# A change to a kernel

A Trainium2 kernel in raw Bass. Each change is traced through the code before it is run; then its result is given, and at the end why.

## The inputs

From the reference program:

~~~python
kernel_name = 'mk_xattn_ffn_d2_seqx_r8_9bba06'
~~~

The reference program's inputs, by name, type and shape:

~~~text
x: float32 [64, 128, 128]
ctx_1024: float32 [64, 120, 128]
mask_Bx1xSxS2_if1: int32 [64, 1, 128, 120]
L0_xattn_Wk: float32 [128, 128]
L0_xattn_Wv: float32 [128, 128]
L0_xattn_bv: float32 [128]
L0_xattn_Wq: float32 [128, 128]
L0_xattn_bq: float32 [128]
L0_xattn_Wo: float32 [128, 128]
L0_xattn_bo: float32 [128]
L0_ffn_Wq: float32 [4, 128, 128]
L0_ffn_bq: float32 [4, 128]
L0_ffn_Wk: float32 [4, 128, 128]
L0_ffn_bk: float32 [4, 128]
L0_ffn_Wv: float32 [4, 128, 128]
L0_ffn_bv: float32 [4, 128]
L0_ffn_Wg1: float32 [128, 128]
L0_ffn_bg1: float32 [128]
L0_ffn_Wg2: float32 [128, 4]
L0_ffn_bg2: float32 [4]
L0_ffn_Wo: float32 [128, 128]
L0_ffn_bo: float32 [128]
L1_xattn_Wq: float32 [128, 128]
L1_xattn_bq: float32 [128]
L1_xattn_Wk: float32 [128, 128]
L1_xattn_bk: float32 [128]
L1_xattn_Wv: float32 [128, 128]
L1_xattn_bv: float32 [128]
L1_xattn_Wo: float32 [128, 128]
L1_xattn_bo: float32 [128]
L1_ffn_router_w: float32 [8, 128]
L1_ffn_w1: float32 [8, 256, 128]
L1_ffn_b1: float32 [8, 256]
L1_ffn_w2: float32 [8, 128, 256]
L1_ffn_b2: float32 [8, 128]
~~~

## The kernel

This version passes the check below. Parts that the changes do not touch are left out, as marked.

~~~python
from contextlib import ExitStack
import numpy as np
import concourse.bass as bass
from concourse import mybir
ALU = mybir.AluOpType
ACT = mybir.ActivationFunctionType
AX_X = mybir.AxisListType.X
F32 = mybir.dt.float32
BF16 = mybir.dt.bfloat16
I32 = mybir.dt.int32
P = 128
GROUP = 4
HEADS = 16
DH = P // HEADS
# ... lines 15 to 20 left out
UNITS = 2 * GROUP
LATER = UNITS + 2
STEPS = LATER + UNITS + 7
QUADS = HEADS // 4
PARTS = (0, 64, 96)
def build(nc, d):
    B, TOK, C = d["x"].shape
    KEYS = d["ctx"].shape[1]
    E0 = d["ffn_bg2"].shape[1]
    E1, HID = d["moe_b1"].shape[1] , d["moe_b1"].shape[2] * P
    FC = HID // P
# ... lines 32 to 34 left out
    def sb(name, shape, dt=F32):
        return ctx.enter_context(nc.sbuf_tensor(name, shape, dt))
    def sem(name, per_group=0):
        s = ctx.enter_context(nc.semaphore(name))
        per[name] = per_group
        due[name] = s
        return s
    due = {}
    def at(g, name, n):
        return g * per[name] + n
    with ctx:
        ident = sb("ident", [P, P])
# ... lines 47 to 64 left out
        xb_w = sb("xb_w", [P, 4, P])
        xb_b = sb("xb_b", [P, 3])
# ... lines 67 to 70 left out
        mo_b2 = sb("mo_b2", [P, P])
# ... lines 72 to 81 left out
        mzT = sb("mzT", [P, GROUP, P])
# ... lines 83 to 89 left out
        xn = [sb(f"xn{i}", [P, GROUP, P]) for i in range(3)]
        XT = sb("XT", [P, GROUP, P])
# ... lines 92 to 118 left out
        wgt = sb("wgt", [P, GROUP, E1])
        qg = sb("qg", [P, GROUP, QUADS, P])
        km = [sb(f"km{i}", [P, GROUP, 4, P]) for i in range(2)]
        vz = [sb(f"vz{i}", [P, GROUP, HEADS, VW]) for i in range(2)]
        kb_c = sb("kb_c", [P, 4])
        kb_b = sb("kb_b", [P, GROUP, 4])
# ... lines 125 to 131 stand in the diff
        oa = sb("oa", [P, 2, P])
        ew0 = sb("ew0", [P, GROUP, HEADS])
        ew = sb("ew", [P, GROUP, HEADS])
# ... lines 135 to 139 left out
        ct32 = sb("ct32", [P, GROUP, P])
        hid = [sb(f"hid{i}", [P, GROUP * P]) for i in range(2)]
        hsc = [sb(f"hsc{i}", [P, GROUP * P]) for i in range(2)]
        psS = [ctx.enter_context(nc.psum_tensor(f"psS{i}", [P, 2, 512], F32)) for i in range(2)]
        psT = ctx.enter_context(nc.psum_tensor("psT", [P, 2, 512], F32))
        psO = ctx.enter_context(nc.psum_tensor("psO", [P, 512], F32))
        psX = ctx.enter_context(nc.psum_tensor("psX", [P, 512], F32))
        def four(t):
            return t[:, :].rearrange("p (b c) -> p b c", b=GROUP)
        consts = sem("consts")
# ... lines 150 to 159 left out
        mtp = sem("mtp", 1)
        mts = sem("mts", 1)
# ... lines 162 to 168 left out
        lb_n = sem("lb_n", 2 * GROUP)
# ... lines 170 to 173 left out
        xcp = sem("xcp", GROUP)
        xcs = sem("xcs", GROUP)
# ... lines 176 to 206 left out
        qc_p = sem("qc_p", GROUP)
        kc_p = sem("kc_p", 1)
        vc_p = sem("vc_p", 1)
        qc_s = sem("qc_s", GROUP)
        kc_s = sem("kc_s", 4)
        vc_s = sem("vc_s", 2)
        s_p = sem("s_p", 2 * UNITS)
        nm_s = sem("nm_s", 2 * UNITS)
        nf_s = sem("nf_s", UNITS)
        sd_s = sem("sd_s", 2 * UNITS)
        pt_p = sem("pt_p", 2 * UNITS)
        pt_s = sem("pt_s", 2 * UNITS)
        pr_s = sem("pr_s", 2 * UNITS)
        pv_p = sem("pv_p", 2 * UNITS)
        oa_s = sem("oa_s", 2 * GROUP)
# ... lines 222 to 224 left out
        os_s = sem("os_s", 2 * GROUP)
        or_s = sem("or_s", 2 * GROUP)
        at_s = sem("at_s", 2 * GROUP)
# ... lines 228 to 237 stand in the diff
        hs_s = sem("hs_s", E1 * FC)
        y_p = sem("y_p", E1 * FC)
        y_s = sem("y_s", GROUP)
        block = ctx.enter_context(nc.Block())
        LOADS = [(ident, "ident"), (identb, "identb"), (sel, "sel"), (gmask, "gmask"), (rmask, "rmask"), (tri, "tri"),
                 (xa_w, "xa_w"), (xa_b, "xa_b"), (bvrep, "bvrep"), (brow, "brow"), (ff_w, "ff_w"),
# ... lines 244 to 252 stand in the diff
                src = d[name]
                if name in ("ff_bg2", "brow"):
                    sp.dma_start(tile[:], src.partition_broadcast(P)).then_inc(consts, 16)
# ... lines 256 to 262 stand in the diff
            sp.dma_start(X[0][:], rows("x", 0)).then_inc(x_in, 16)
            sp.dma_start(ctx_in[0:KEYS, :, :], rows("ctx", 0)).then_inc(c_in, 16)
            sp.dma_start(msk_in[:], rows("mask", 0)).then_inc(m_in, 16)
            with sp.Fori(1, NG) as g:
                sp.wait_ge(ctp, at(g - 1, "ctp", 1))
                sp.dma_start(ctx_in[0:KEYS, :, :], rows("ctx", g * GROUP)).then_inc(c_in, 16)
                sp.wait_ge(mzs, at(g - 1, "mzs", 1))
                sp.dma_start(msk_in[:], rows("mask", g * GROUP)).then_inc(m_in, 16)
                sp.wait_ge(xa_new, at(g - 1, "xa_new", GROUP))
                sp.dma_start(X[0][:], rows("x", g * GROUP)).then_inc(x_in, 16)
                sp.wait_ge(y_s, at(g - 1, "y_s", GROUP))
                sp.dma_start(rows("out", g * GROUP - GROUP), X[4][:]).then_inc(x_out, 16)
            sp.wait_ge(y_s, at(NG - 1, "y_s", GROUP))
            sp.dma_start(rows("out", (NG - 1) * GROUP), X[4][:]).then_inc(x_out, 16)
            sp.wait_ge(x_out, 16 + 16 * NG)
        @block.gpsimd
        def _(gp):
            nc.gpsimd.memset(mo_b2[:], 0.0).then_inc(fills, 1)
            for v in vz:
                nc.gpsimd.memset(v[:], 0.0).then_inc(fills, 1)
            nc.gpsimd.memset(mr[:], 0.0).then_inc(fills, 1)
# ... lines 284 to 291 left out
            gp.wait_ge(consts, ALL_CONSTS)
# ... lines 293 to 334 left out
        def _(act):
            act.wait_ge(consts, ALL_CONSTS)
            act.wait_ge(fills, FILLS)
            act.wait_ge(fold_p, 2)
            nc.scalar.activation(wvo[:], psX[:, 0:P], ACT.Copy).then_inc(fold_s, 1)
# ... lines 340 to 342 left out
            def hidden(g, first, end):
                if g is None:
                    return
                for n in range(first, end):
                    act.wait_ge(h_p, at(g, "h_p", n + 1))
                    if n >= 2:
                        act.wait_ge(hs_s, at(g, "hs_s", n - 1))
                    nc.scalar.activation(hid[n % 2][:], psS[n % 2][:, 0, :], ACT.Gelu,
                                         bias=mo_b1[:, n // FC, n % FC:n % FC + 1]).then_inc(h_s, 1)
            def v_copy(w, src, nk, done):
                src = src[0:nk, :].rearrange("p (n u r) -> p n u r", u=2, r=DH)
                dst = vz[w][0:nk].rearrange("p b (m u) w -> p (b m) u w", u=2)
                for u in range(2):
                    nc.scalar.activation(dst[:, :, u, 16 * u:16 * u + DH], src[:, :, u, :],
                                         ACT.Copy).then_inc(done, 1)
            def k_copy_c(g, first, end):
                for r in range(first, end):
                    nc.scalar.activation(km[1][:, :, r, 0:KEYS], four(psX)[:, :, 0:KEYS], ACT.Identity,
# ... lines 361 to 370 stand in the diff
                        i = w * UNITS + n
                        if 2 <= n < UNITS + 2:
                            act.wait_ge(pt_p, at(g, "pt_p", i - 1))
                            if i >= 4:
                                act.wait_ge(pv_p, at(g, "pv_p", i - 3))
                            nc.scalar.activation(pt[n % 2][0:nk], psT[0:nk].rearrange(
                                "p a (h t) -> p (a h) t", t=P), ACT.Copy).then_inc(pt_s, 1)
                        if n % 2 == 0 and 4 <= n < UNITS + 4:
                            act.wait_ge(pv_p, at(g, "pv_p", i - 2))
                            nc.scalar.activation(oa[:], psO[:, 0:2 * P].rearrange(
                                "p (a t) -> p a t", a=2), ACT.Copy).then_inc(oa_s, 1)
                    for w in range(2):
                        n = s - w * LATER
                        if 0 <= n < UNITS:
                            probabilities(g, w, n)
                        if n % 2 == 0 and 6 <= n < UNITS + 6:
                            transposed_out(g, w, n // 2 - 3)
                    if nxt is not None:
                        branch_a(nxt, s)
            def branch_a(a, s):
                if s == 18:
                    act.wait_ge(ctp, at(a, "ctp", 1))
                    nc.scalar.activation(CT[:, :, 0:KEYS], four(psS[0][:, 0, :])[:, :, 0:KEYS],
                                         ACT.Copy).then_inc(cts, 1)
                if s == 19:
                    act.wait_ge(ka_p, at(a, "ka_p", 1))
                    nc.scalar.activation(ka[:, :, 0:KEYS], four(psS[1][:, 0, :])[:, :, 0:KEYS],
                                         ACT.Copy).then_inc(ka_s, 1)
                    act.wait_ge(xtp, at(a, "xtp", 1))
                    nc.scalar.activation(XT[:], four(psS[0][:, 1, :]), ACT.Copy).then_inc(xts, 1)
                    act.wait_ge(va_p, at(a, "va_p", 1))
                    nc.scalar.activation(va[0:KEYS], four(psS[1][:, 1, :])[0:KEYS], ACT.Copy).then_inc(va_s, 1)
                if s == 21:
                    act.wait_ge(nma_s, at(a, "nma_s", 1))
                    for b in range(GROUP):
                        nc.scalar.activation(pa[:, b, 0:KEYS], psS[1][:, 0, b * P:b * P + KEYS], ACT.Exp,
                                             bias=nma[:, b:b + 1], accum_out=dena[:, b:b + 1]).then_inc(pa_s, 1)
                if s == 22:
                    act.wait_ge(pta_p, at(a, "pta_p", 1))
                    nc.scalar.activation(pta[0:KEYS], four(psS[0][:, 1, :])[0:KEYS], ACT.Copy).then_inc(pta_s, 1)
            def probabilities(g, w, n):
                i = w * UNITS + n
                nk = (TOK, KEYS)[w]
# ... lines 414 to 419 left out
                for r in range(4):
                    h = n % 2 * HALF + 4 + r
                    nc.scalar.activation(pr[n % 2][:, 4 + r, 0:nk], psS[n % 2][:, 1, r * nk:(r + 1) * nk],
                                         ACT.Exp, bias=nm[:, n // 2, h:h + 1])
                act.wait_ge(sd_s, at(g, "sd_s", i + 1))
                nc.scalar.activation(pr[n % 2][:, 0:4, 0:nk], sd[n % 2][:, :, 0:nk], ACT.Exp).then_inc(pr_s, 1)
# ... lines 426 to 429 left out
            def transposed_out(g, w, b):
                bias = bc[:, b, 2:3] if w == 0 else xb_b[:, 2:3]
                act.wait_ge(at_p, at(g, "at_p", w * GROUP + b + 1))
                nc.scalar.activation(attT[:], psX[:, 0:P], ACT.Identity, bias=bias).then_inc(atT_s, 1)
            def front(a, d_):
                if d_ is not None:
                    act.wait_ge(xdp, at(d_, "xdp", 1))
                    nc.scalar.activation(XD[:], four(psT[:, 0, :]), ACT.Copy).then_inc(xds, 1)
                if a is not None:
                    act.wait_ge(xtp, at(a, "xtp", 2))
                    nc.scalar.activation(XT[:], four(psO), ACT.Copy).then_inc(xts, 1)
                    act.wait_ge(kc_p, at(a, "kc_p", 1))
                    k_copy_c(a, 0, 2)
                if d_ is not None:
                    top_exp(d_, 1, E1)
                if a is not None:
                    k_copy_c(a, 2, 4)
                    act.wait_ge(vc_p, at(a, "vc_p", 1))
                    v_copy(1, psT[:, 0, :], KEYS, vc_s)
# ... lines 449 to 454 stand in the diff
                top_exp(a, 0, E0)
                hidden(d_, 3, LAST)
                act.wait_ge(bc_s, at(a, "bc_s", 3))
                act.wait_ge(k_p, at(a, "k_p", 1))
                for b in range(GROUP):
# ... lines 460 to 467 stand in the diff
            for s in range(STEPS):
                branch_a(0, s)
            front(0, None)
# ... lines 471 to 476 left out
        def _(ve_):
            dve = ve_
            dve.wait_ge(consts, ALL_CONSTS)
            dve.wait_ge(fills, FILLS)
            dve.wait_ge(fold_s, 1)
            nc.vector.tensor_tensor(bo_a[:], psX[:, P:2 * P], brow[:, 0, :], ALU.add).then_inc(fold_s, 1)
            nc.vector.tensor_tensor(kb_c[:], rmask[:], xb_b[:, 1:2].broadcast_to([P, 4]),
# ... lines 484 to 497 left out
            def normalise(g, layer):
                dve.wait_ge(ln_s, at(g, "ln_s", 2 * layer + 2))
                dve.wait_ge(ln_r, at(g, "ln_r", layer + 1))
                for b in range(GROUP):
                    nc.vector.tensor_scalar(xn[layer][:, b, :], X[layer][:, b, :], mv[layer][:, b, 0:1],
                                            rstd[layer][:, b:b + 1], ALU.subtract, ALU.mult).then_inc(ln_n, 1)
# ... lines 504 to 511 left out
            def normalise_batch(g, w, b):
                i = w * GROUP + b
                k = 2 * w
                dve.wait_ge(lb_r, at(g, "lb_r", i + 1))
                nc.vector.tensor_scalar(xn[k][:, b, :], X[w + 2][:, b, :], mv[k][:, b, 0:1],
                                        rstd[k][:, b:b + 1], ALU.subtract, ALU.mult).then_inc(lb_n, 1)
            def top2_ranks(g, which, n):
                base = 10 * which
                dve.wait_ge(lg_p, at(g, "lg_p", which + 1))
                src = psT[:, 1, 0:GROUP * n].rearrange("p (b e) -> p b e", b=GROUP)
                L = lg[:, :, 0:n]
                if which == 0:
                    nc.vector.tensor_tensor(
                        L, src, ff_bg2[:].rearrange("p (o e) -> p o e", o=1).broadcast_to([P, GROUP, n]),
                        ALU.add).then_inc(tk, 1)
                else:
                    nc.vector.tensor_copy(L, src).then_inc(tk, 1)
                dve.wait_ge(tk, at(g, "tk", base + 1))
                other = L.rearrange("p b (o e) -> p b o e", o=1).broadcast_to([P, GROUP, n, n])
                own = L.rearrange("p b (e o) -> p b e o", o=1).broadcast_to([P, GROUP, n, n])
                T = tri[:, 0:n, 0:n].rearrange("p (o e) f -> p o e f", o=1).broadcast_to([P, GROUP, n, n])
                nc.vector.tensor_reduce(lmx[:], L, AX_X, ALU.max)
                nc.vector.tensor_tensor(gt[:, :, 0:n, 0:n], other, own, ALU.is_gt)
                nc.vector.tensor_tensor(eq[:, :, 0:n, 0:n], other, own, ALU.is_equal).then_inc(tk, 1)
                dve.wait_ge(tk, at(g, "tk", base + 2))
                nc.vector.tensor_tensor(ld[:, :, 0:n], L, lmx[:].rearrange(
                    "p (b o) -> p b o", o=1).broadcast_to([P, GROUP, n]), ALU.subtract).then_inc(tk, 1)
                nc.vector.tensor_tensor(eqt[:, :, 0:n, 0:n], eq[:, :, 0:n, 0:n], T, ALU.mult).then_inc(tk, 1)
                dve.wait_ge(tk, at(g, "tk", base + 4))
                nc.vector.tensor_tensor(rk2[:, :, 0:n, 0:n], gt[:, :, 0:n, 0:n], eqt[:, :, 0:n, 0:n],
                                        ALU.add).then_inc(tk, 1)
                dve.wait_ge(tk, at(g, "tk", base + 5))
                nc.vector.tensor_reduce(rank[:, :, 0:n], rk2[:, :, 0:n, 0:n], AX_X, ALU.add).then_inc(tk, 1)
            def top2_weights(g, which, n):
                base = 10 * which
                dve.wait_ge(tk, at(g, "tk", base + 6))
                dve.wait_ge(le_s, at(g, "le_s", which + 1))
                nc.vector.scalar_tensor_tensor(out=ls[:, :, 0:n], in0=rank[:, :, 0:n], scalar=1.5,
                                               in1=le[:, :, 0:n], op0=ALU.is_lt, op1=ALU.mult).then_inc(tk, 1)
                dve.wait_ge(tk, at(g, "tk", base + 7))
                nc.vector.tensor_reduce(lsum[:], ls[:, :, 0:n], AX_X, ALU.add).then_inc(tk, 1)
                dve.wait_ge(tk, at(g, "tk", base + 8))
                nc.vector.reciprocal(lrec[:], lsum[:]).then_inc(tk, 1)
                dve.wait_ge(tk, at(g, "tk", base + 9))
# ... lines 556 to 575 stand in the diff
                    for w in range(2):
                        n = s - w * LATER
                        if n % 2 == 1 and 7 <= n < UNITS + 7:
                            head_add(g, w, (n - 7) // 2)
                            statistics_batch(g, w, (n - 7) // 2)
                    for w in range(2):
# ... lines 582 to 589 stand in the diff
                if s == 16:
                    statistics(a, 0)
                if s == 17:
                    normalise(a, 0)
                if s == 20:
                    dve.wait_ge(qa_p, at(a, "qa_p", 1))
                    nc.vector.tensor_scalar(qa[:], four(psS[0][:, 0, :]), xa_b[:, 0:1], float(P) ** -0.5,
                                            ALU.add, ALU.mult).then_inc(qa_s, 1)
                if s == 21:
                    dve.wait_ge(sa_p, at(a, "sa_p", 1))
                    nc.vector.tensor_reduce(nma[:], four(psS[1][:, 0, :])[:, :, 0:KEYS], AX_X, ALU.max,
                                            negate=True).then_inc(nma_s, 1)
                if s == 23:
# ... lines 603 to 607 left out
                    for b in range(GROUP):
                        nc.vector.scalar_tensor_tensor(
                            out=X[1][:, b, :], in0=psS[1][:, 1, b * P:(b + 1) * P], scalar=rda[:, b:b + 1],
# ... lines 611 to 613 left out
            def group_heads(b, src, bias, done):
                nc.vector.scalar_tensor_tensor(
                    out=qg[:, b], in0=src.rearrange("p (o t) -> p o t", o=1).broadcast_to([P, QUADS, P]),
                    scalar=bias, in1=gmask[:].rearrange("p (j o) -> p j o", o=1).broadcast_to([P, QUADS, P]),
                    op0=ALU.add, op1=ALU.mult).then_inc(done, 1)
            def less_maximum(g, w, n):
                b, half = n // 2, n % 2
                i = w * UNITS + n
                nk = (TOK, KEYS)[w]
                dve.wait_ge(s_p, at(g, "s_p", i + 1))
                src = psS[n % 2][:, :, 0:4 * nk].rearrange("p a (h t) -> p a h t", h=4)
                m = nm[:, b, half * HALF:(half + 1) * HALF]
                nc.vector.tensor_reduce(m.rearrange("p (a h) -> p a h", a=2), src, AX_X, ALU.max,
# ... lines 627 to 631 left out
                if i >= 2:
                    dve.wait_ge(pr_s, at(g, "pr_s", i - 1))
                nc.vector.tensor_tensor(
                    sd[n % 2][:, :, 0:nk], src[:, 0],
                    m[:, 0:4].rearrange("p (h o) -> p h o", o=1).broadcast_to([P, 4, nk]),
# ... lines 637 to 639 left out
            def head_out(g, which, b):
                i = which * GROUP + b
                dve.wait_ge(to_p, at(g, "to_p", i + 1))
                O = psX[:, 0:2 * P].rearrange("p (h w) -> p h w", w=16)
                if which == 1:
                    dve.wait_ge(ew_s, at(g, "ew_s", b + 1))
                    M = psX[:, 2 * P:4 * P].rearrange("p (h w) -> p h w", w=16)
                    nc.vector.tensor_tensor(mvt[:], M, ew[:, b, :].rearrange(
                        "p (h o) -> p h o", o=1).broadcast_to([P, HEADS, 16]), ALU.mult).then_inc(os_s, 1)
# ... lines 649 to 656 left out
                nc.vector.tensor_tensor(att[:], O[:, :, 0:DH], orec[:].rearrange(
                    "p (h o) -> p h o", o=1).broadcast_to([P, HEADS, DH]), ALU.mult).then_inc(at_s, 1)
            def head_add(g, which, b):
# ... lines 660 to 662 left out
                nc.vector.tensor_tensor(X[which + 2][:, b, :], psX[:, 0:P], XB[which + 1][:, b, :],
                                        ALU.add).then_inc(x_new, 1)
            def scale_hidden(g, first, end):
                if g is None:
                    return
                for n in range(first, end):
                    dve.wait_ge(h_s, at(g, "h_s", n + 1))
                    dve.wait_ge(cb_p, at(g, "cb_p", n // FC + 1))
                    if n >= 2:
# ... lines 672 to 678 stand in the diff
                nc.vector.tensor_scalar(mbig[:], mz[:], -BIG, None, ALU.mult).then_inc(mzs, 1)
                nc.vector.tensor_reduce(anym[:], mz[:], AX_X, ALU.max).then_inc(mzs, 1)
                dve.wait_ge(mzs, at(g, "mzs", 3))
# ... lines 682 to 711 stand in the diff
                scale_hidden(d_, 1, 2)
                if a is not None:
                    top2_weights(a, 0, E0)
                scale_hidden(d_, 2, 4)
                for e in range(E0):
# ... lines 717 to 722 stand in the diff
                        wgt[:, :, 0:E0].rearrange("p b (o e) -> p b o e", o=1).broadcast_to([P, GROUP, 3, E0]),
                        ALU.mult).then_inc(bc_s, 1)
                    dve.wait_ge(bc_s, at(a, "bc_s", 1))
                    nc.vector.tensor_reduce(bc[:], bt[:], AX_X, ALU.add).then_inc(bc_s, 1)
                    dve.wait_ge(bc_s, at(a, "bc_s", 2))
                    nc.vector.tensor_tensor(kb_b[:], bc[:, :, 1:2].broadcast_to([P, GROUP, 4]),
                                            rmask[:].rearrange("p (o r) -> p o r", o=1)
# ... lines 730 to 742 stand in the diff
                    for b in range(GROUP):
                        nc.vector.tensor_tensor(X[4][:, b, :], psS[1][:, 1, b * P:(b + 1) * P], X[3][:, b, :],
                                                ALU.add).then_inc(y_s, 1)
            def mixed_weights(g, e):
                for b in range(GROUP):
                    if e == 0:
                        nc.vector.tensor_scalar(wc[:, b, :], ff_w[:, e, :], wgt[:, b, e:e + 1], None,
                                                ALU.mult).then_inc(wc_s, 1)
                    else:
                        dve.wait_ge(wc_s, at(g, "wc_s", (e - 1) * GROUP + b + 1))
                        nc.vector.scalar_tensor_tensor(out=wc[:, b, :], in0=ff_w[:, e, :],
                                                       scalar=wgt[:, b, e:e + 1], in1=wc[:, b, :],
                                                       op0=ALU.mult, op1=ALU.add).then_inc(wc_s, 1)
            for s in range(STEPS):
# ... lines 757 to 764 left out
        def _(pe):
            def mm(out, lhsT, rhs, start=True, stop=True, **kw):
                return nc.tensor.matmul(out, lhsT, rhs, start=start, stop=stop, **kw)
            pe.wait_ge(consts, ALL_CONSTS)
            pe.wait_ge(fills, FILLS)
            mm(psX[:, 0:P], xa_w[:, 2, :], xa_w[:, 3, :]).then_inc(fold_p, 1)
            mm(psX[:, P:2 * P], bvrep[:], xa_w[:, 3, :]).then_inc(fold_p, 1)
            pe.wait_ge(fold_s, 2)
            def transpose_x(g, layer, dst):
                for b in range(GROUP):
                    pe.wait_ge(ln_n, at(g, "ln_n", layer * GROUP + b + 1))
                    last = nc.tensor.transpose(dst[:, b * P:(b + 1) * P], xn[layer][:, b, :], ident[:])
                last.then_inc(xtp, 1)
            def masked_v(b):
                v = vz[1][0:KEYS, b, :, :].rearrange("p (m u) w -> p m (u w)", u=2)
                for u in range(2):
# ... lines 781 to 805 stand in the diff
                        if n % 2 == 0 and 6 <= n < UNITS + 6:
# ... lines 807 to 817 stand in the diff
                if s == 18:
                    pe.wait_ge(c_in, at(a, "c_in", 16))
                    if before is not None:
                        pe.wait_ge(pr_s, at(before, "pr_s", 2 * UNITS - 1))
                    for b in range(GROUP):
                        last = nc.tensor.transpose(psS[0][:, 0, b * P:b * P + KEYS], ctx_in[0:KEYS, b, :],
                                                   ident[0:KEYS, 0:KEYS])
                    last.then_inc(ctp, 1)
                if s == 19:
                    pe.wait_ge(cts, at(a, "cts", 1))
                    if before is not None:
                        pe.wait_ge(pr_s, at(before, "pr_s", 2 * UNITS))
                    mm(four(psS[1][:, 0, :])[:, :, 0:KEYS], xa_w[:, 1, :], CT[:, :, 0:KEYS]).then_inc(ka_p, 1)
                    transpose_x(a, 0, psS[0][:, 1, :])
                    for b in range(GROUP):
                        last = mm(psS[1][0:KEYS, 1, b * P:(b + 1) * P], CT[:, b, 0:KEYS], wvo[:])
                    last.then_inc(va_p, 1)
                if s == 20:
                    pe.wait_ge(xts, at(a, "xts", 1))
                    mm(psS[0][:, 0, :], xa_w[:, 0, :], XT[:].rearrange("p b t -> p (b t)")).then_inc(qa_p, 1)
                if s == 21:
                    pe.wait_ge(qa_s, at(a, "qa_s", 1))
                    pe.wait_ge(ka_s, at(a, "ka_s", 1))
                    for b in range(GROUP):
                        last = mm(psS[1][:, 0, b * P:b * P + KEYS], qa[:, b, :], ka[:, b, 0:KEYS])
                    last.then_inc(sa_p, 1)
                if s == 22:
                    for b in range(GROUP):
                        pe.wait_ge(pa_s, at(a, "pa_s", b + 1))
                        last = nc.tensor.transpose(psS[0][0:KEYS, 1, b * P:(b + 1) * P], pa[:, b, 0:KEYS],
                                                   ident[:])
                    last.then_inc(pta_p, 1)
                if s == 23:
                    pe.wait_ge(pta_s, at(a, "pta_s", 1))
                    pe.wait_ge(va_s, at(a, "va_s", 1))
# ... lines 853 to 862 stand in the diff
                if half == 0:
                    if which == 0:
                        pe.wait_ge(q_s, at(g, "q_s", b + 1))
                        pe.wait_ge(k_s, at(g, "k_s", 4 * b + 4))
                    else:
                        pe.wait_ge(qc_s, at(g, "qc_s", b + 1))
                        pe.wait_ge(kc_s, at(g, "kc_s", 4))
                if i >= 2:
                    pe.wait_ge(pr_s, at(g, "pr_s", i - 1))
                for a in range(2):
                    out = psS[n % 2][:, a, 0:4 * nk]
                    if which == 1:
                        mm(out, identb[:], mbig[:, b, :].rearrange(
                            "p (o k) -> p o k", o=1).broadcast_to([P, 4, nk]), stop=False)
                    last = mm(out, qg[:, b, 2 * half + a, :], km[which][:, b, :, 0:nk], start=which == 0)
                last.then_inc(s_p, 1)
            def transpose_probs(g, which, nk, n):
                i = which * UNITS + n
                pe.wait_ge(pr_s, at(g, "pr_s", i + 1))
# ... lines 882 to 886 left out
                for h in range(HALF):
                    last = nc.tensor.transpose(psT[0:nk, h // 4, (h % 4) * P:(h % 4 + 1) * P],
                                               pr[n % 2][:, h, 0:nk], ident[:])
                last.then_inc(pt_p, 1)
            def values(g, which, nk, m):
                b, half = m // 2, m % 2
                i = which * GROUP + b
                pe.wait_ge(pt_s, at(g, "pt_s", which * UNITS + m + 1))
# ... lines 895 to 899 left out
                if i >= 1 and half == 0:
                    pe.wait_ge(oa_s, at(g, "oa_s", i))
# ... lines 902 to 908 left out
            def heads_back(g, which, b):
                i = which * GROUP + b
                pe.wait_ge(oa_s, at(g, "oa_s", i + 1))
# ... lines 912 to 921 left out
            def output(g, which, b):
# ... lines 923 to 925 left out
                mm(psX[:, 0:P], attT[:], wo).then_inc(out_p, 1)
            def hidden(g, n):
                if n >= 2:
                    pe.wait_ge(h_s, at(g, "h_s", n - 1))
                mm(psS[n % 2][:, 0, :], mo_w1[:, n // FC, (n % FC) * P:(n % FC + 1) * P],
                   XD[:].rearrange("p b t -> p (b t)")).then_inc(h_p, 1)
            def combine(g, e):
                if e >= 1:
                    pe.wait_ge(hs_s, at(g, "hs_s", e * FC))
                mm(psS[0][:, 1, :], sel[:, e, :], mp[:].rearrange("p b t -> p (b t)")).then_inc(cb_p, 1)
            def experts(g, first, end):
                if g is None:
                    return
                for n in range(first, end):
                    if n + 2 < E1 * FC:
                        hidden(g, n + 2)
                    pe.wait_ge(hs_s, at(g, "hs_s", n + 1))
                    if n % FC == FC - 1 and n // FC + 1 < E1:
                        combine(g, n // FC + 1)
                    for b in range(GROUP):
                        last = mm(psS[1][:, 1, b * P:(b + 1) * P], hsc[n % 2][:, b * P:(b + 1) * P],
                                  mo_w2[:, n // FC, n % FC, :], start=False, stop=n == E1 * FC - 1,
                                  skip_group_check=True)
                    last.then_inc(y_p, 1)
            def front(a, d_):
                if d_ is not None:
                    for b in range(GROUP):
                        pe.wait_ge(lb_n, at(d_, "lb_n", GROUP + b + 1))
                        last = nc.tensor.transpose(psT[:, 0, b * P:(b + 1) * P], xn[2][:, b, :], ident[:])
                    last.then_inc(xdp, 1)
                    pe.wait_ge(xds, at(d_, "xds", 1))
                    for b in range(GROUP):
                        last = mm(psT[:, 1, b * E1:(b + 1) * E1], XD[:, b, :], mo_r[:])
                    last.then_inc(lg_p, 1)
                    if a is not None:
                        pe.wait_ge(xa_new, at(a, "xa_new", GROUP))
                    hidden(d_, 0)
                    hidden(d_, 1)
                if a is not None:
                    transpose_x(a, 1, psO)
                    mm(four(psX)[:, :, 0:KEYS], xb_w[:, 1, :], CT[:, :, 0:KEYS]).then_inc(kc_p, 1)
                    for b in range(GROUP):
                        last = mm(psT[0:KEYS, 0, b * P:(b + 1) * P], CT[:, b, 0:KEYS], xb_w[:, 2, :])
                    last.then_inc(vc_p, 1)
# ... lines 970 to 976 stand in the diff
                        last = nc.tensor.transpose(psX[:, b * P:(b + 1) * P], mr[:, b, :], ident[:])
                    last.then_inc(cr_p, 1)
                if a is not None:
                    pe.wait_ge(g1r_s, at(a, "g1r_s", 1))
                    if d_ is not None:
                        pe.wait_ge(tk, at(d_, "tk", 10 + 1))
                    for b in range(GROUP):
# ... lines 984 to 1000 stand in the diff
                        mq = mm(psT[:, 0, b * P:(b + 1) * P], wc[:, b, 0:P], XT[:, b, :])
                        mk = mm(psT[:, 1, b * P:(b + 1) * P], wc[:, b, P:2 * P], XT[:, b, :])
                    mq.then_inc(q_p, 1)
                    mk.then_inc(k_p, 1)
                    pe.wait_ge(mts, at(a, "mts", 1))
# ... lines 1006 to 1014 stand in the diff
            with pe.Fori(1, NG) as g:
                attention(g - 1, g)
                front(g, g - 1)
            attention(NG - 1, None)
            front(None, NG - 1)
def lay_out(inputs):
# ... lines 1021 to 1023 left out
    E1, HID, _ = w1.shape
    FC = HID // P
    sel = np.zeros((P, HEADS, P), np.float32)
    for h in range(HEADS):
        for p0 in PARTS:
            sel[p0 + h, h, :] = 1.0
# ... lines 1030 to 1038 left out
    a = {
        "x": f["x"], "ctx": f["ctx_1024"], "mask": f["mask_Bx1xSxS2_if1"].reshape(f["x"].shape[0], P, -1),
        "ident": eye, "identb": eye.astype(bf), "sel": sel.astype(bf), "gmask": gmask, "rmask": rmask, "tri": tri,
        "xa_w": T(np.stack([f["L0_xattn_Wq"].T, f["L0_xattn_Wk"].T, f["L0_xattn_Wv"], f["L0_xattn_Wo"].T], 1)),
        "xa_b": T(np.stack([f["L0_xattn_bq"], f["L0_xattn_bv"], f["L0_xattn_bv"]], 1)),
        "bvrep": T(np.broadcast_to(f["L0_xattn_bv"][:, None], (P, P))),
# ... lines 1045 to 1049 left out
        "xb_w": T(np.stack([f["L1_xattn_" + w].T for w in ("Wq", "Wk", "Wv", "Wo")], 1)),
# ... lines 1051 to 1068 left out
    E1 = arrays["in_mo_b1"].shape[1]
# ... lines 1070 to 1074 left out
~~~

## The check

Each version is built for the chip and then run in the instruction-level simulator with its race detector on. The run must end, and the outputs must be finite and agree with the reference within bounds. A version can fail by a data race, a semaphore race, a deadlock, NaN or inf, wrong values, a read of memory that it has not written, or a refusal by the build. The simulator fills memory that was never written with NaN and refuses most reads of bytes that still belong to an earlier tile.

## Change 1, to the kernel above

~~~diff
--- before.py
+++ after.py
@@ -125,7 +125,8 @@
         nm = sb("nm", [P, GROUP, HEADS])
         mr = sb("mr", [P, GROUP, P])
         mp = sb("mp", [P, GROUP, P], BF16)
-        mres = sb("mres", [P, GROUP, P])
+        wb = sb("wb", [P, GROUP, E1], BF16)
+        wres = sb("wres", [P, GROUP, E1])
         sd = [sb(f"sd{i}", [P, 4, P]) for i in range(2)]
         pr = [sb(f"pr{i}", [P, HALF, P]) for i in range(2)]
         pt = [sb(f"pt{i}", [P, HALF, P]) for i in range(2)]
@@ -228,10 +229,10 @@
         at_p = sem("at_p", 2 * GROUP)
         atT_s = sem("atT_s", 2 * GROUP)
         out_p = sem("out_p", 2 * GROUP)
-        cr_s = sem("cr_s", 2)
+        cr_s = sem("cr_s", 6)
         cr_p = sem("cr_p", 1)
         c32_s = sem("c32_s", 1)
-        cp_s = sem("cp_s", 4)
+        cp_s = sem("cp_s", 1)
         h_p = sem("h_p", E1 * FC)
         cb_p = sem("cb_p", E1)
         h_s = sem("h_s", E1 * FC)
@@ -244,9 +245,9 @@
                  (ff_b, "ff_b"), (ff_g1, "ff_g1"), (ff_bg1, "ff_bg1"), (ff_g2, "ff_g2"),
                  (ff_bg2, "ff_bg2"), (ff_wo, "ff_wo"), (xb_w, "xb_w"), (xb_b, "xb_b"), (mo_r, "mo_r"),
                  (mo_w1, "mo_w1"), (mo_b1, "mo_b1"), (mo_w2, "mo_w2")]
-        ALL_CONSTS = 16 * (len(LOADS) + 1)
+        ALL_CONSTS = 16 * (len(LOADS) + len(PARTS))
         FILLS = 7
-        LAST = E1 * FC - 3
+        LAST = E1 * FC - 2
         @block.sync
         def _(sp):
             for tile, name in LOADS:
@@ -256,7 +257,8 @@
                 else:
                     sp.dma_start(tile[:], src).then_inc(consts, 16)
             sp.wait_ge(fills, FILLS)
-            sp.dma_start(mo_b2[0:E1, :], d["mo_b2"]).then_inc(consts, 16)
+            for p0 in PARTS:
+                sp.dma_start(mo_b2[p0:p0 + E1, :], d["mo_b2"]).then_inc(consts, 16)
             def rows(name, first):
                 return d[name][bass.ds(first, GROUP), :, :].rearrange("b t c -> t b c")
             sp.sem_inc(x_out, 16)
@@ -361,10 +363,10 @@
                                          bias=kb_c[:, r:r + 1], scale=rmask[:, r:r + 1]).then_inc(kc_s, 1)
             def attention(g, nxt):
                 for s in range(STEPS):
-                    if s % 2 == 0 and 10 <= s < 10 + 2 * GROUP:
-                        b = (s - 10) // 2
+                    if s % 2 == 0 and 8 <= s < 8 + 2 * GROUP:
+                        b = (s - 8) // 2
                         act.wait_ge(xcp, at(g, "xcp", b + 1))
-                        nc.scalar.activation(XT[:, b, :], psS[0][:, 0, 0:P], ACT.Copy).then_inc(xcs, 1)
+                        nc.scalar.activation(XT[:, b, :], psO[:, 2 * P:3 * P], ACT.Copy).then_inc(xcs, 1)
                     for w in range(2):
                         n = s - w * LATER
                         nk = (TOK, KEYS)[w]
@@ -449,6 +451,9 @@
                     act.wait_ge(g1_p, at(a, "g1_p", 1))
                     nc.scalar.activation(g1[:], psO[:, 0:GROUP], ACT.Relu, bias=ff_bg1[:, 0:1],
                                          scale=1.0 / TOK).then_inc(g1_s, 1)
+                if d_ is not None:
+                    act.wait_ge(cr_p, at(d_, "cr_p", 1))
+                    nc.scalar.activation(ct32[:], four(psX), ACT.Copy).then_inc(c32_s, 1)
                 hidden(d_, 0, 3)
                 if a is None:
                     return hidden(d_, 3, E1 * FC)
@@ -460,8 +465,7 @@
                     for r in range(4):
                         nc.scalar.activation(km[0][:, b, r, :], psT[:, 1, b * P:(b + 1) * P], ACT.Identity,
                                              bias=kb_b[:, b, r:r + 1], scale=rmask[:, r:r + 1]).then_inc(k_s, 1)
-                    if b < 3:
-                        hidden(d_, LAST + b, LAST + b + 1)
+                    hidden(d_, LAST + b, min(LAST + b + 1, E1 * FC))
                 act.wait_ge(v_p, at(a, "v_p", 1))
                 v_copy(0, psO, TOK, v_s)
             act.wait_ge(fold_s, 3)
@@ -556,20 +560,27 @@
                 nc.vector.tensor_tensor(wgt[:, :, 0:n], ls[:, :, 0:n], lrec[:].rearrange(
                     "p (b o) -> p b o", o=1).broadcast_to([P, GROUP, n]), ALU.mult).then_inc(tk, 1)
                 dve.wait_ge(tk, at(g, "tk", base + 10))
-            def parts(counter, n0, src):
-                nc.vector.tensor_copy(mp[:], src[:]).then_inc(counter, 1)
-                dve.wait_ge(counter, n0(1))
-                nc.vector.tensor_tensor(mres[64:P], src[64:P], mp[64:P], ALU.subtract).then_inc(counter, 1)
-                dve.wait_ge(counter, n0(2))
-                nc.vector.tensor_copy(mp[64:P], mres[64:P]).then_inc(counter, 1)
-                dve.wait_ge(counter, n0(3))
-                nc.vector.tensor_tensor(mp[96:P], mres[96:P], mp[96:P], ALU.subtract).then_inc(counter, 1)
+            def weight_parts(g):
+                part = [mr[:, :, p0:p0 + E1] for p0 in PARTS]
+                nc.vector.tensor_copy(wb[:], wgt[:]).then_inc(cr_s, 1)
+                dve.wait_ge(cr_s, at(g, "cr_s", 1))
+                nc.vector.tensor_copy(part[0], wb[:]).then_inc(cr_s, 1)
+                nc.vector.tensor_tensor(wres[:], wgt[:], wb[:], ALU.subtract).then_inc(cr_s, 1)
+                dve.wait_ge(cr_s, at(g, "cr_s", 3))
+                nc.vector.tensor_copy(wb[:], wres[:]).then_inc(cr_s, 1)
+                dve.wait_ge(cr_s, at(g, "cr_s", 4))
+                nc.vector.tensor_copy(part[1], wb[:]).then_inc(cr_s, 1)
+                nc.vector.tensor_tensor(part[2], wres[:], wb[:], ALU.subtract).then_inc(cr_s, 1)
             def attention(g, nxt):
                 for s in range(STEPS):
-                    if s % 2 == 0 and 10 <= s < 10 + 2 * GROUP:
-                        b = (s - 10) // 2
+                    for w in range(2):
+                        n = s - w * LATER
+                        if n % 2 == 0 and 8 <= n < UNITS + 8:
+                            normalise_batch(g, w, (n - 8) // 2)
+                    if s % 2 == 1 and 9 <= s < 9 + 2 * GROUP:
+                        b = (s - 9) // 2
                         dve.wait_ge(qc_p, at(g, "qc_p", b + 1))
-                        group_heads(b, psS[0][:, 1, 0:P], xb_b[:, 0:1], qc_s)
+                        group_heads(b, psO[:, 3 * P:4 * P], xb_b[:, 0:1], qc_s)
                     for w in range(2):
                         if 0 <= s - w * LATER < UNITS:
                             less_maximum(g, w, s - w * LATER)
@@ -582,8 +593,6 @@
                         n = s - w * LATER
                         if n % 2 == 1 and 5 <= n < UNITS + 5:
                             head_out(g, w, (n - 5) // 2)
-                        if n % 2 == 0 and 8 <= n < UNITS + 8:
-                            normalise_batch(g, w, (n - 8) // 2)
                     if nxt is not None:
                         branch_a(nxt, s)
             def branch_a(a, s):
@@ -672,7 +681,7 @@
                         dve.wait_ge(y_p, at(g, "y_p", n - 1))
                     nc.vector.tensor_tensor(hsc[n % 2][:], psS[0][:, 1, :], hid[n % 2][:],
                                             ALU.mult).then_inc(hs_s, 1)
-            def mask_tiles(g):
+            def mask_values(g):
                 dve.wait_ge(m_in, at(g, "m_in", 16))
                 nc.vector.tensor_scalar(mz[:], msk_in[:], 0.0, None, ALU.is_equal).then_inc(mzs, 1)
                 dve.wait_ge(mzs, at(g, "mzs", 1))
@@ -682,30 +691,24 @@
                 nc.vector.tensor_scalar(floor0[:], anym[:], -HUGE, HUGE, ALU.mult, ALU.add).then_inc(mzs, 1)
                 dve.wait_ge(mzs, at(g, "mzs", 4))
                 nc.vector.tensor_scalar(floor[:], floor0[:], -MASKED, None, ALU.add).then_inc(mzs, 1)
-                dve.wait_ge(mtp, at(g, "mtp", 1))
-                nc.vector.tensor_copy(mzT[0:KEYS], four(psO)[0:KEYS]).then_inc(mts, 1)
             def front(a, d_):
+                if d_ is not None:
+                    top2_ranks(d_, 1, E1)
                 if a is not None:
                     normalise(a, 1)
                 if d_ is not None:
-                    top2_ranks(d_, 1, E1)
+                    top2_weights(d_, 1, E1)
+                    weight_parts(d_)
                 if a is not None:
                     dve.wait_ge(xts, at(a, "xts", 2))
                     nc.vector.tensor_reduce(pooled[:], XT[:], AX_X, ALU.add).then_inc(pool_s, 1)
-                if d_ is not None:
-                    top2_weights(d_, 1, E1)
-                    nc.vector.tensor_copy(mr[:, :, 0:E1], wgt[:]).then_inc(cr_s, 1)
-                    hi = mr[:, :, 64:P].rearrange("p b (s w) -> p b s w", s=2)[:, :, :, 0:E1]
-                    nc.vector.tensor_copy(hi, wgt[:].rearrange("p b (o h) -> p b o h", o=1)
-                                          .broadcast_to([P, GROUP, 2, E1])).then_inc(cr_s, 1)
                 if a is not None:
                     dve.wait_ge(g1_s, at(a, "g1_s", 1))
                     nc.vector.tensor_copy(g1r[:], g1[:].rearrange("p (b o) -> p b o", o=1)
                                           .broadcast_to([P, GROUP, P])).then_inc(g1r_s, 1)
                 if d_ is not None:
                     dve.wait_ge(cr_p, at(d_, "cr_p", 1))
-                    nc.vector.tensor_copy(ct32[:], four(psX)).then_inc(c32_s, 1)
-                    parts(cp_s, lambda k: at(d_, "cp_s", k), four(psX))
+                    nc.vector.tensor_copy(mp[:], four(psX)).then_inc(cp_s, 1)
                 scale_hidden(d_, 0, 1)
                 if a is not None:
                     top2_ranks(a, 0, E0)
@@ -717,6 +720,11 @@
                     if a is not None:
                         mixed_weights(a, e)
                     scale_hidden(d_, 4 + 2 * e, 6 + 2 * e)
+                    if a is not None and e == 0:
+                        mask_values(a)
+                    if a is not None and e == 2:
+                        dve.wait_ge(mtp, at(a, "mtp", 1))
+                        nc.vector.tensor_copy(mzT[0:KEYS], four(psO)[0:KEYS]).then_inc(mts, 1)
                 if a is not None:
                     nc.vector.tensor_tensor(
                         bt[:], ff_b[:].rearrange("p (o k) e -> p o k e", o=1).broadcast_to([P, GROUP, 3, E0]),
@@ -730,13 +738,11 @@
                                             .broadcast_to([P, GROUP, 4]), ALU.mult).then_inc(bc_s, 1)
                 scale_hidden(d_, 12, LAST)
                 if a is not None:
-                    mask_tiles(a)
                     dve.wait_ge(q_p, at(a, "q_p", 1))
                 for b in range(GROUP):
                     if a is not None:
                         group_heads(b, psT[:, 0, b * P:(b + 1) * P], bc[:, b, 0:1], q_s)
-                    if b < 3:
-                        scale_hidden(d_, LAST + b, LAST + b + 1)
+                    scale_hidden(d_, LAST + b, min(LAST + b + 1, E1 * FC))
                 if d_ is not None:
                     dve.wait_ge(y_p, at(d_, "y_p", E1 * FC))
                     dve.wait_ge(x_out, at(d_, "x_out", 16))
@@ -781,25 +787,34 @@
                     o = psX[:, 2 * P:4 * P].rearrange("p (m u w) -> p m u w", u=2, w=16)[:, :, u, :]
                     mm(o, mzT[0:KEYS, b, :], v[:, :, u * (VW + 16):u * (VW + 16) + 16])
             def attention(g, nxt):
-                for s in range(STEPS):
+                for s in range(1, STEPS):
                     steps = [(w, s - w * LATER) for w in range(2)]
-                    c_query = s % 2 == 0 and 10 <= s < 10 + 2 * GROUP
+                    for w, n in steps:
+                        if 0 <= n < UNITS:
+                            scores(g, w, (TOK, KEYS)[w], n)
+                    c_input = s % 2 == 0 and 8 <= s < 8 + 2 * GROUP
+                    if c_input:
+                        pe.wait_ge(oa_s, at(g, "oa_s", (2, 3, 4, 4)[(s - 8) // 2]))
+                        pe.wait_ge(lb_n, at(g, "lb_n", (s - 8) // 2 + 1))
+                        nc.tensor.transpose(psO[:, 2 * P:3 * P], xn[0][:, (s - 8) // 2, :],
+                                            ident[:]).then_inc(xcp, 1)
+                    c_query = s % 2 == 1 and 9 <= s < 9 + 2 * GROUP
                     if c_query:
-                        pe.wait_ge(xcs, at(g, "xcs", (s - 10) // 2 + 1))
-                        mm(psS[0][:, 1, 0:P], xb_w[:, 0, :], XT[:, (s - 10) // 2, :]).then_inc(qc_p, 1)
-                    if not c_query:
-                        unit_scores(g, steps)
+                        pe.wait_ge(oa_s, at(g, "oa_s", (3, 4, 4, 5)[(s - 9) // 2]))
+                        mm(psO[:, 3 * P:4 * P], xb_w[:, 0, :], XT[:, (s - 9) // 2, :]).then_inc(qc_p, 1)
                     for w, n in steps:
                         if n % 2 == 1 and 7 <= n < UNITS + 7:
                             output(g, w, (n - 7) // 2)
                     for w, n in steps:
                         if 2 <= n < UNITS + 2:
                             transpose_probs(g, w, (TOK, KEYS)[w], n - 2)
+                    if c_input:
+                        pe.wait_ge(xcs, at(g, "xcs", (s - 8) // 2 + 1))
+                    if c_query:
+                        pe.wait_ge(qc_s, at(g, "qc_s", (s - 9) // 2 + 1))
                     for w, n in steps:
                         if 3 <= n < UNITS + 3:
                             values(g, w, (TOK, KEYS)[w], n - 3)
-                    if c_query:
-                        unit_scores(g, steps)
                     for w, n in steps:
                         if n % 2 == 1 and 5 <= n < UNITS + 5:
                             heads_back(g, w, (n - 5) // 2)
@@ -807,11 +822,6 @@
                             pe.wait_ge(at_s, at(g, "at_s", w * GROUP + n // 2 - 2))
                             nc.tensor.transpose(psX[:, 0:P], att[:].rearrange("p h c -> p (h c)"),
                                                 ident[:]).then_inc(at_p, 1)
-                    if s % 2 == 1 and 9 <= s < 9 + 2 * GROUP:
-                        pe.wait_ge(pr_s, at(g, "pr_s", s - 2))
-                        pe.wait_ge(lb_n, at(g, "lb_n", (s - 9) // 2 + 1))
-                        nc.tensor.transpose(psS[0][:, 0, 0:P], xn[0][:, (s - 9) // 2, :],
-                                            ident[:]).then_inc(xcp, 1)
                     if nxt is not None:
                         branch_a(nxt, s, g)
             def branch_a(a, s, before):
@@ -853,10 +863,6 @@
                     for b in range(GROUP):
                         last = mm(psS[1][:, 1, b * P:(b + 1) * P], pta[0:KEYS, b, :], va[0:KEYS, b, :])
                     last.then_inc(oa_p, 1)
-            def unit_scores(g, steps):
-                for w, n in steps:
-                    if 0 <= n < UNITS:
-                        scores(g, w, (TOK, KEYS)[w], n)
             def scores(g, which, nk, n):
                 b, half = n // 2, n % 2
                 i = which * UNITS + n
@@ -970,7 +976,7 @@
                     pe.wait_ge(pool_s, at(a, "pool_s", 1))
                     mm(psO[:, 0:GROUP], ff_g1[:], pooled[:]).then_inc(g1_p, 1)
                 if d_ is not None:
-                    pe.wait_ge(cr_s, at(d_, "cr_s", 2))
+                    pe.wait_ge(cr_s, at(d_, "cr_s", 6))
                     if a is not None:
                         pe.wait_ge(kc_s, at(a, "kc_s", 4))
                     for b in range(GROUP):
@@ -984,17 +990,20 @@
                         last = mm(psT[:, 1, b * E0:(b + 1) * E0], g1r[:, b, :], ff_g2[:])
                     last.then_inc(lg_p, 1)
                 if d_ is not None:
-                    pe.wait_ge(cp_s, at(d_, "cp_s", 4))
+                    pe.wait_ge(cp_s, at(d_, "cp_s", 1))
                     combine(d_, 0)
+                    pe.wait_ge(c32_s, at(d_, "c32_s", 1))
                     for b in range(GROUP):
                         mm(psS[1][:, 1, b * P:(b + 1) * P], ct32[:, b, :], mo_b2[:], start=b == 0, stop=False,
                            skip_group_check=True)
-                experts(d_, 0, LAST - 1)
+                experts(d_, 0, 7)
                 if a is not None:
                     pe.wait_ge(mzs, at(a, "mzs", 1))
                     for b in range(GROUP):
                         last = nc.tensor.transpose(psO[0:KEYS, b * P:(b + 1) * P], mz[:, b, :], ident[:])
                     last.then_inc(mtp, 1)
+                experts(d_, 7, LAST - 2)
+                if a is not None:
                     pe.wait_ge(vc_s, at(a, "vc_s", 2))
                     for b in range(GROUP):
                         pe.wait_ge(wc_s, at(a, "wc_s", (E0 - 1) * GROUP + b + 1))
@@ -1006,9 +1015,11 @@
                     for b in range(GROUP):
                         last = mm(psO[:, b * P:(b + 1) * P], XT[:, b, :], wc[:, b, 2 * P:3 * P])
                     last.then_inc(v_p, 1)
-                experts(d_, LAST - 1, E1 * FC)
-                if d_ is not None and a is not None:
-                    pe.wait_ge(y_s, at(d_, "y_s", GROUP))
+                experts(d_, LAST - 2, E1 * FC)
+                if a is not None:
+                    scores(a, 0, TOK, 0)
+                    if d_ is not None:
+                        pe.wait_ge(y_s, at(d_, "y_s", GROUP))
             for s in range(STEPS):
                 branch_a(0, s, None)
             front(0, None)
~~~

### Trace

1. Hunks in order.
 - `wb` (bf16) and `wres`, both [P,4,E1], replace `mres`.
 - `cr_s` counts 6 per group, `cp_s` counts 1.
 - `ALL_CONSTS` grows to `len(LOADS)+3`, `LAST` becomes E1*FC-2, and `mo_b2` is loaded at partitions 0, 64 and 96.
 - ACT copies `XT` from `psO[:,2P:3P]` at s=8,10,12,14.
 - ACT copies `psX` to `ct32`, and the tail `hidden` calls use min().
 - DVE: `weight_parts` replaces `parts`; `normalise_batch` moves to the head of the step; the c query comes from `psO[:,3P:4P]` at s=9..15.
 - `mask_values` and the `mzT` copy move into the expert loop, and the front is reordered.
 - PE: `range(1, STEPS)`, scores first, c transpose and query in `psO`, new splits of `experts`, and `scores(a,0,TOK,0)` at the end of the front.

2. Loads. The sync queue issues one DMA per entry plus three, so 16*(len+3) is reached exactly. The three `mo_b2` writes follow `wait_ge(fills, FILLS)`, so the memset is ordered first. 96+E1 stays within 128, and the `sel` rows use `p0 + h` up to 111. SBUF shrinks: `mres` held 2048 bytes per partition.

3. `weight_parts`. The increments are 1 `wb`, 2 part 0, 3 `wres`. The wait for 3 covers both readers of `wb` before its rewrite. Then come 4 (`wb` again), the wait for 4, and parts 1 and 2 give 5 and 6. PE waits for 6. The values are hi = bf16(w), mid = bf16(w-hi), lo = the remainder. After the transpose they lie on rows 0+, 64+ and 96+, where `sel` has ones and `mo_b2` now has copies. `mp` keeps hi and mid exactly. The sum is right for `combine` and for the bias product. The other columns of `mr` keep the zeros of the fill. Can `mr` be rewritten while PE reads it? DVE waited on the previous `cr_p` one front earlier.

4. Expert counts. `scale_hidden(d_, 12, LAST)` after four pairs fits E1*FC=16, LAST=14. The tail gives b=0: 14, b=1: 15, b=2: range(16,16), b=3: range(17,16), both empty. All 16 are covered on ACT and DVE.

5. Front progress with 16 units. DVE e=0 scales 4 and 5, then runs `mask_values` (`mzs` 1..5). e=1 scales 6 and 7. PE `experts(d_,0,7)` needs `hs_s` 7, then `mzs` 1, and increments `mtp`. DVE n=9 needs `y_p` 8, which is expert 7, issued after `mtp`; nothing there waits on DVE's `mzT` copy. At e=2 DVE waits for `mtp` and copies. PE's `pe.wait_ge(mts, at(a, "mts", 1))` stands before the v matmuls reuse `psO`. Experts 7..11 need `hs_s` 12, given at e=3, and `wc_s` 16 precedes that. Scale 13 needs `y_p` 12 (expert 11) and h_s 14 (`hidden(13)`, issued by expert 11). Then `q_p` is available. Scale 14 needs `y_p` 13, expert 12, which needs `hs_s` 13. No cycle appears.

6. Front order. `top2_ranks(d_,1)` now precedes `normalise(a,1)`. PE's `xdp`, `xds` and logits do not need `ln_n` of layer 1. `top2_weights` waits for `le_s`; ACT reaches `top_exp` after `xtp` 2 and `kc_p`, which need `normalise(a,1)`, now already issued. The pool reduction follows, then PE's `g1`. ACT's g1 comes before its wait on `cr_p`, so DVE's `g1_s` wait is met.

7. Early `scores`. It writes both banks of `psS[0]`. Last readers: ACT's gelu of unit 14 and DVE's scale with bank 1, both covered by `hs_s` 16 in the last expert. With `d_` None, `qa_s` and `pta_s` cover them. `q_s` 1 and `k_s` 4 come from the front tail and do not depend on PE's later `y_s` wait. Unit 1 goes to `psS[1]` after `y_s`. Unit 0 is issued once, because the loop starts at 1.

8. `psO` in attention is one bank. ACT's copy of pair b needs the value unit 2b+1, issued at s=2b+4.
 - s=8: the `oa_s` 2 wait closes pairs 0 and 1; pair 2 needs unit 5, issued only after `xcs` 1.
 - s=9: `oa_s` 3, the query, then `qc_s` 1 before unit 6.
 - s=10: `oa_s` 3, `xcs` 2, unit 7.
 - s=11, 12, 13: `oa_s` 4; the first unit of w=1 at s=13 follows `qc_s` 3.
 - s=14: `oa_s` 4, `xcs` 4, then unit 1 of w=1.
 - s=15: `oa_s` 5.
 In each case PE is alone in the bank while it writes, and ACT and DVE never read it together. A start flag between two halves clears bits, not data, as the Trainium skill's PSUM page says. The body of `values` is left out; a half's accumulation is issued in one call, so the transpose cannot split it.

9. Step waits. At s=8 ACT first waits for `xcp` 1, which needs `lb_n` 1, from DVE's head of s=8, from statistics at s=7, from `out_p` at s=7, from ACT at s=6. `lb_r` is not incremented in ACT's printed attention lines; the GpSimd loop is left out, so its order is not judged. Scores of w=1 at s=10,12,14,16 need `qc_s` 1..4, given at s=9,11,13,15. `xn[0]` is rewritten at s=17, after DVE waited for `qc_p` 4. `XT` is rewritten at s=19 behind `xtp`.

10. `psX` after `cr_p`. ACT runs `activation(ct32[:], four(psX), ...)` and DVE runs `tensor_copy(mp[:], four(psX))`, each behind `cr_p` only. Does anything order them? `g1_s` lies before ACT's copy and `c32_s` is waited on only by PE, so they may overlap. Both only read, so the bytes are not in conflict. The Trainium skill's PSUM page states that a ScalarE read with a VectorE read of one bank and quadrant collides on hardware. Whether the race detector counts two reads is not settled by the printed lines. PE's next writes to `psX` lie behind `cp_s` and `c32_s`, so no write races with either read.

11. Weighing. Counts, values and orderings close. The only open place is the double read of `psX`: if the detector counts read pairs, it fails as a data race, possibly in the first front with a `d_`. The riskiest new write, the c transpose into `psO`, is closed by `pe.wait_ge(oa_s, ...)` and by the `xcs`/`qc_s` waits before `values`. A conventional detector needs a write in the pair, so a pass is the likelier forecast, with B as the alternative.

Verdict before the run: it passes the check (chance of passing: 62 in 100).

### Result

The version failed with a data race.

~~~text
PsumBankConflict: PSUM bank conflict (core 0): Activation READ(psX) and the earlier DVE READ(psX) both use PSUM bank 7, partitions 0-31, and nothing orders them: the earlier instruction is DVE instruction #244 and engine Activation is only synchronized with DVE instructions through #242.
Prior Instruction I-1625 : DVE TensorCopy wait:S[cr_p]>=R[DVE_DVE___fori_1163_i_snap_1166] out=[dt.bfloat16@mp_set:[[512, 128], [1, 512]]] in=[dt.float32@psX_set:[[512, 128], [1, 512]]]  update:S[cp_s]++1
Current Instruction I-681 : ACT Activation wait:S[cr_p]>=R[Activation_Activation___fori_348_i_snap_351] out=[dt.float32@ct32_set:[[512, 128], [1, 512]]] in=[dt.float32@psX_set:[[512, 128], [1, 512]], 0, 1, 0] func=ActivationFunctionType.Copy  update:S[c32_s]++1
~~~

## Trying a fix

Step 10 found this: DVE #244 is the `tensor_copy` into `mp`, the ACT instruction the copy into `ct32`. Both read `psX`, bank 7, behind `cr_p`; ACT knows DVE only through #242. ACT should wait for `cp_s`, already incremented by that DVE copy.

~~~diff
--- before.py
+++ after.py
@@ -454,4 +454,5 @@
                 if d_ is not None:
                     act.wait_ge(cr_p, at(d_, "cr_p", 1))
+                    act.wait_ge(cp_s, at(d_, "cp_s", 1))
                     nc.scalar.activation(ct32[:], four(psX), ACT.Copy).then_inc(c32_s, 1)
                 hidden(d_, 0, 3)
~~~

ACT's read now starts after DVE's has completed. No cycle arises: DVE reaches that copy after `le_s`, `xts` and `g1_s`, all given earlier by ACT, and PE waits for `c32_s` only after `combine`. Counts stay the same, and later `cp_s` increments follow the counted one on DVE. The remaining risk is a second fault hidden in the expert loop, the early `scores` or the final values. Chance of passing: 85 in 100.

The patched version passed the check.

The pass confirms that ordering ACT's read behind DVE's copy closes the reported conflict; the patched version was not run on a chip. It cures the fault and keeps the change. The two `psX` reads can no longer overlap, and ACT's `hidden(d_, 0, 3)` also comes after DVE's copy. The retained ACT wait on `cr_p` is redundant, since DVE's copy already follows `cr_p`. DVE waiting on `c32_s` before its copy is another place. The body of `top_exp` is left out, so the try's statement that ACT gives `le_s` earlier rests on lines that are not printed; the passing run shows no deadlock.

## Why change 1 failed

The deciding rule, from the message and the Trainium skill's PSUM page, is that two engines may not use one bank and quadrant unordered, two reads included. Before the change both copies were on DVE, so no second engine read `psX` there.

A chip would be harmed too if the reads overlap, which a shared release makes likely (not run). The page reports `PSUM_COLLISION` for ScalarE-read with VectorE-read, with colliding readers mostly getting wrong data.

The trace in hindsight. Step 10 recalled the rule about read against read, then left the question open: "Whether the race detector counts two reads is not settled by the printed lines". Step 11 settled it by assumption: "A conventional detector needs a write in the pair".

Nothing printed supports that assumption, and the rule that step 10 had cited is a bank rule rather than a rule about bytes. Step 10's phrase "the bytes are not in conflict" answers the wrong question. The PSUM page says a different address in the same bank and quadrant still collides. With that rule applied, the two `cr_p` waits decide the case before any run.

The recounts of `cr_s` in step 3, the expert units in step 4 and the `oa_s` waits in step 8 hold. The patched version passed with those counts unchanged.

To carry over. When a change leaves two different engines accessing one PSUM bank and quadrant, look for waits that order the two accesses, whether they read or write and whichever addresses they use. A shared wait on the producer is not enough, even when neither access writes.
